# A change to a kernel

A Trainium2 kernel in raw Bass. Each change is traced through the code before it is run; then its result is given, and at the end why.

## The inputs

From the reference program:

~~~python
kernel_name = 'mk_macaron_d2_jaxref_r8_6f1f97'
~~~

The reference program's inputs, by name, type and shape:

~~~text
L0_attn_x: float32 [2, 512, 256]
L0_attn_w_qkv: float32 [256, 768]
L0_attn_w_out: float32 [256, 256]
L0_attn_ln_scale: float32 [16]
L0_attn_ln_bias: float32 [16]
L0_ffn_weight: float32 [256, 256]
L0_ffn_lora_A: float32 [8, 16, 256]
L0_ffn_lora_B: float32 [8, 256, 16]
L0_ffn_router_w: float32 [8, 256]
L1_attn_Wq: float32 [256, 256]
L1_attn_Wk: float32 [256, 256]
L1_attn_Wv: float32 [256, 256]
L1_attn_Wo: float32 [256, 256]
L1_attn_lambda_q1: float32 [8]
L1_attn_lambda_k1: float32 [8]
L1_attn_lambda_q2: float32 [8]
L1_attn_lambda_k2: float32 [8]
L1_attn_subln_weight: float32 [16]
L1_ffn_gate_w: float32 [32, 256]
L1_ffn_w1: float32 [32, 256, 176]
L1_ffn_w2: float32 [32, 176, 256]
L1_ffn_w3: float32 [32, 256, 176]
L1_ffn_sw1: float32 [256, 352]
L1_ffn_sw2: float32 [352, 256]
L1_ffn_sw3: float32 [256, 352]
~~~

## The kernel

This version passes the check below. Parts that the changes do not touch are left out, as marked.

~~~python
from contextlib import ExitStack
import concourse.bass as bass
from concourse import mybir
F32 = mybir.dt.float32
BF16 = mybir.dt.bfloat16
U32 = mybir.dt.uint32
ALU = mybir.AluOpType
ACT = mybir.ActivationFunctionType
AX_X = mybir.AxisListType.X
P = 128
B, N, D = 2, 512, 256
T = B * N // P
TB = N // P
C = D // P
# ... lines 15 to 18 left out
HD = 16
MU = 4
RUNS = [(0, 3, 0, 1), (3, 3, 0, 2), (6, 2, 0, 0)]
KPARTS = 5
LAMBDA_INIT = 0.8 - 0.6 * 2.718281828459045 ** (-0.3 * 12)
SCALE1 = 8.0 ** -0.5
# ... lines 25 to 32 left out
class Chain:
    def __init__(self, eng, sem):
        self.eng, self.sem, self.n = eng, sem, 0
    def link(self, ins):
        ins.then_inc(self.sem, 1)
        self.n += 1
        self.eng.wait_ge(self.sem, self.n)
def macaron_kernel(nc, d, out):
    ctx = ExitStack()
    with ctx:
        def sb(name, shape, dt=F32):
            return ctx.enter_context(nc.sbuf_tensor(name, shape, dt))
        def sem(name):
            return ctx.enter_context(nc.semaphore(name))
        parts = [nc.dram_tensor(f"parts{n}", [2, B, D // w, KPARTS, w, N], BF16, kind="Internal").ap()
                 for n, w in enumerate((HD, HD // 2))]
        xbuf = [nc.dram_tensor(f"xbuf{n}", [SLOTS, ROW], F32, kind="Internal").ap() for n in range(2)]
        y_dram = [nc.dram_tensor(f"y{n}", [B * N + 2 * P, D], F32, kind="Internal").ap() for n in range(2)]
        X = sb("X", [P, T, D])
        XN = sb("XN", [P, T, D])
        XT = sb("XT", [P, C, B * N])
        V = sb("V", [P, T, D])
# ... lines 55 to 61 left out
        stack_mem = sb("stack_mem", [P, 8192])
        e_mem = sb("e_mem", [P, 4096])
# ... lines 64 to 72 left out
        tok = sb("tok", [P, T])
        empty = sb("empty", [P, 2, ROW])
# ... lines 75 to 81 stand in the diff
        mv = sb("mv", [P, T, 2])
        rv = sb("rv", [P, T])
# ... lines 84 to 98 left out
        nm = sb("nm", [P, 2, TB, MU])
        nmr = sb("nmr", [P, TB, MU])
        one = sb("one", [P, 1])
        turn = sb("turn", [P, 1])
# ... lines 103 to 115 left out
        PS = ctx.enter_context(nc.psum_tensor("PS", [P, 8, 512], F32))
        KS = [stack_mem[:, 2048 * r:2048 * r + 1024].bitcast(BF16).rearrange("p (m t) -> p m t", m=MU) for r in range(4)]
        QS = [stack_mem[:, 2048 * r + 1024:2048 * r + 2048].bitcast(BF16).rearrange("p (m t) -> p m t", m=MU) for r in range(4)]
        E = [e_mem[:, 2048 * r:2048 * r + 2048].rearrange("p (m t) -> p m t", m=MU) for r in range(2)]
        Y4 = [stack_mem[:, 512 * r:512 * r + 512] for r in range(4)]
        SQ = [stack_mem[:, 2048 + 512 * r:2560 + 512 * r] for r in range(2)]
        R1 = [stack_mem[:, 3072 + 512 * r:3584 + 512 * r] for r in range(2)]
        xn_mem = XN[:, :, :].rearrange("p t d -> p (t d)")
        PT = [[mem.bitcast(BF16).rearrange("p (x t) -> p x t", x=4) for mem in three] for three in (
            (stack_mem[:, 4096:5120], stack_mem[:, 5120:6144], stack_mem[:, 6144:7168]),
# ... lines 126 to 132 stand in the diff
        ZF = e_mem[:, 2560:2560 + 512]
        Z = ZF.rearrange("p (t e r) -> p t e r", t=4, e=LE)
# ... lines 135 to 138 left out
        SRC = [take(stack_mem, TOPK * ROW).rearrange("p (k r) -> p k r", k=TOPK) for _ in range(2)]
# ... lines 140 to 153 left out
        HE = [[take(e_mem, INTER) for _ in range(2)] for _ in range(2)]
        GE = [[take(e_mem, INTER) for _ in range(2)] for _ in range(2)]
        rms = stack_mem[:, 0:4 * P].rearrange("p (k h) -> p k h", k=4)
# ... lines 157 to 170 stand in the diff
        rms_in rms_var rms_rstd
        g_logits g_shift g_exp g_mask g_pos g_weight g_copy g_scatter0 g_scatter1
        s_h s_silu s_g s_gt_psum s_gt s_out s_y y_stored
        e_xb0 e_xb1 e_xb2 e_xb3 e_w20 e_w21 e_w22 e_w23 e_meta e_xbt_psum e_xbt e_h e_silu e_g e_gt_psum e_gt e_out e_ob y_added stack_pad pool_turn sw13_in u0_masked u0_rec u1_rec u1_diff sp_mid u1_sp a0_full""".split()
        S = {n: sem(n) for n in names}
        stk = [sem(f"stack_in{r}") for r in range(4)]
        block = ctx.enter_context(nc.Block())
        def bc(ap, shape, dim):
            return ap.unsqueeze(dim).broadcast_to(shape)
# ... lines 180 to 186 stand in the diff
            sp.dma_start(LB[:, :], d["lb"]).then_inc(S["ffw_in"], 16)
            for dst, src in ((rope_c, "rope_c"), (rope_s, "rope_s"), (empty, "empty")):
                sp.dma_start(dst[:, :, :], d[src]).then_inc(S["const_in"], 16)
            sp.dma_start(WA[:, :, :], d["wa0"]).then_inc(S["attn0_in"], 16)
            for j, name in enumerate(("ln_scale", "ln_bias")):
                sp.dma_start(lnsb[:, j:j + 1], bc(d[name], [P // HD, HD], 0)).then_inc(S["attn0_in"], 16)
            sp.dma_start(SW2[:, :, :], d["sw2"]).then_inc(S["shared_in"], 16)
# ... lines 194 to 200 stand in the diff
                    sp.dma_start(xbuf[n].rearrange("(e s p) r -> p e s r", s=2, p=P)[:, :, s, :],
                                 bc(empty[:, s, :], [P, NE, ROW], 1)).then_inc(S["init_rows"], 16)
                sp.dma_start(y_dram[n][B * N:, :].rearrange("(s p) d -> p s d", p=P), empty[:, :, 0:D])\
                    .then_inc(S["init_rows"], 16)
# ... lines 205 to 211 stand in the diff
                    for h in range(C):
                        maps = slice(h * (P // w), (h + 1) * (P // w))
# ... lines 214 to 228 stand in the diff
                        sp.wait_ge(S["e_meta"], n * NE + e - NB + 1)
                        sp.wait_ge(S["e_xbt_psum"], n * NE + e - NB + 1)
# ... lines 231 to 241 left out
                        load(NB * h + k, k)
            def store_tiles(n):
# ... lines 244 to 275 stand in the diff
            max_rows(15, 3)
# ... lines 277 to 281 left out
            sp.dma_start(out.rearrange("b n d -> (b n) d"), y_dram[1][0:B * N, :]).then_inc(S["final_store"], 16)
            sp.wait_ge(S["final_store"], 16)
        @block.tensor
        def _(pe):
            mm = nc.tensor.matmul
            def transposes(turn, ready, value):
                for tt in range(4):
                    pe.wait_ge(ready, value(tt))
                    for c in range(C):
                        for h in range(2):
                            t = 2 * tt + h
                            o = c * 256 + h * P
                            last = nc.tensor.transpose(PS[:, tt, o:o + P], XN[:, t, c * P:(c + 1) * P], ident[:, :])
                    last.then_inc(S["xt_psum"], 1)
# ... lines 296 to 299 left out
            def ffn(n):
                ln_transposes(2 * n)
                for g in range(2):
                    if g:
                        pe.wait_ge(S["ff_done"], 2 * n + 1)
                    for i in range(4):
                        t = 4 * g + i
                        if i % 2 == 0:
                            pe.wait_ge(S["xt_ready"], 4 * LN_TURN[2 * n] + t // 2 + 1)
# ... lines 309 to 312 left out
                    pe.wait_ge(S["xt_ready"], 4 * LN_TURN[2 * n] + 4)
# ... lines 314 to 317 left out
                    for i in range(4):
                        last = mm(PS[:, 4 + i, 0:D], ZS[:, i * P:(i + 1) * P], LB[:, :],
                                  start=False, stop=True, skip_group_check=True)
# ... lines 321 to 327 stand in the diff
                    pe.wait_ge(S["xt_ready"], 4 * (2 + 4 * k) + tt + 1)
                    for h in range(2):
                        for c in range(C):
# ... lines 331 to 333 left out
            def attn0():
                ln_transposes(1)
                pe.wait_ge(S["attn0_in"], 48)
                for s in range(T + 3):
                    if s < T:
                        pe.wait_ge(S["xt_ready"], 4 + s // 2 + 1)
# ... lines 340 to 348 left out
                    if t >= 0:
                        pe.wait_ge(S["a0_norm"], t + 1)
                        pe.wait_ge(S["xt_ready"], 8)
# ... lines 352 to 356 left out
                        last.then_inc(S["sp_psum"], 1)
# ... lines 358 to 364 left out
                def turn_rows(u, b, fresh):
# ... lines 366 to 368 left out
                    for i in range(TB):
                        last = nc.tensor.transpose(PS[:, 6 + b, i * P:(i + 1) * P], OS[:, b, i * P:(i + 1) * P], ident[:, :])
# ... lines 371 to 377 stand in the diff
                                pe.wait_ge(S["u0_square"], 8 * u + 2 * j + hp - 1)
                            elif hp == 0:
                                pe.wait_ge(S["a0_full"], T)
                                pe.wait_ge(S["a0_rope"], T)
# ... lines 382 to 389 stand in the diff
                        if j >= 2:
# ... lines 391 to 406 left out
            def route(n):
                ln_transposes(3 + 2 * n)
                pe.wait_ge(S["shared_in"], 32)
                pe.wait_ge(S["sw13_in"], 16 * (n + 1))
                pe.wait_ge(S["xt_ready"], 4 * LN_TURN[3 + 2 * n] + 4)
# ... lines 412 to 455 left out
            def experts(n):
# ... lines 457 to 504 left out
                pe.wait_ge(S["w13_in"], 64)
# ... lines 506 to 516 left out
            def attn1():
                ln_transposes(4)
                pe.wait_ge(S["attn1_in"], 16)
                pe.wait_ge(S["xt_ready"], 4 * 5 + 4)
                for r in range(8):
                    b, x, half = r // 4, r // 2 % 2, r % 2
                    if r >= 2:
                        pe.wait_ge(S["sp_rest"], T + r - 1)
# ... lines 525 to 527 left out
                    last.then_inc(S["sp_psum"], 1)
                for t in range(T):
                    if t >= 2:
                        pe.wait_ge(S["a1_v"], t - 1)
# ... lines 532 to 544 stand in the diff
                    if not first:
                        pe.wait_ge(S["u1_rows"], w - 2)
                    for i in range(TB):
                        last = nc.tensor.transpose(MT[:, i * P:(i + 1) * P], mp[:, i, :, :].rearrange("p c m -> p (c m)"),
# ... lines 549 to 555 stand in the diff
                    last.then_inc(S["u1_av"], 1)
# ... lines 557 to 561 left out
                def unit(i4, u4, first=False, last=False):
# ... lines 563 to 566 left out
                    for j in range(TB):
                        if j == 1 and not final:
                            turn_maxima(u + 1, first and u4 < 2)
                        if j == 2 and not (first and u4 == 0):
                            if final:
                                pe.wait_ge(S["u1_rows"], u - 1)
# ... lines 573 to 589 stand in the diff
                            av(u, u4 % 2, j - 1)
                        elif not (first and u4 == 0):
# ... lines 592 to 603 stand in the diff
                    for u4 in range(4):
                        unit(i4, u4)
# ... lines 606 to 611 left out
            pe.wait_ge(S["const_in"], 16 * 8)
            pe.wait_ge(S["pool_const"], 4)
            pe.wait_ge(S["ffw_in"], 32)
# ... lines 615 to 624 left out
        @block.vector
# ... lines 626 to 634 stand in the diff
                ch.link(last)
                ch.link(v.tensor_scalar(rv[:, :], mv[:, :, 1], EPS, None, ALU.add))
                v.reciprocal(rv[:, :], rv[:, :]).then_inc(S["ln_var"], 1)
                dve.wait_ge(S["ln_rstd"], n + 1)
                for t in range(T):
# ... lines 640 to 646 stand in the diff
                    dve.wait_ge(S["ff_psum"], q + 1)
                    ch.link(v.tensor_reduce(m4[:, :], logits, AX_X, ALU.max))
                    v.tensor_tensor(el[:, :, :], logits, bc(m4[:, :], [P, 4, LE], 2), ALU.subtract)\
# ... lines 650 to 663 left out
                    v.tensor_tensor(Z, PS[:, 4:8, D:D + LE * RANK].rearrange("p t (e r) -> p t e r", e=LE),
                                    bc(g4[:, :, :], [P, 4, LE, RANK], 3), ALU.mult).then_inc(S["ff_z"], 1)
                    dve.wait_ge(S["ff_out"], q + 1)
                    x4 = X[:, 4 * g:4 * g + 4, :]
# ... lines 668 to 680 stand in the diff
                for s in range(T + 3):
                    if s < T:
                        r, i = s % 2, s % TB
# ... lines 684 to 696 left out
                    if 0 <= t < T:
# ... lines 698 to 702 left out
                        v.tensor_scalar(hs2[:, r, :], hs1[:, r, :], 1.0 / HD, None, ALU.mult).then_inc(S["a0_mean"], 1)
# ... lines 704 to 785 left out
            def weights(n, t):
                src = SRC[t % 2]
# ... lines 788 to 795 left out
            def shared(n):
# ... lines 797 to 802 left out
                def add(t):
# ... lines 804 to 816 left out
            def experts(n):
                def turned(e, k, fresh=False):
# ... lines 819 to 821 left out
                    v.tensor_copy(XBT[k % 2], PS[:, k % 2, :].rearrange("p (c s) -> p c s", c=C)).then_inc(S["e_xbt"], 1)
# ... lines 823 to 842 left out
                        step(NB * h + k, k, h)
# ... lines 844 to 853 stand in the diff
                v.tensor_reduce(m4[:, 1:2], lam[:, :], AX_X, ALU.add).then_inc(S["lam_sum"], 1)
                dve.wait_ge(S["lam_exp"], 1)
                ch.link(v.scalar_tensor_tensor(lam[:, 0:1], lam[:, 2:3], -LAMBDA_INIT, lam[:, 1:2], ALU.add, ALU.subtract))
                ch.link(v.tensor_scalar(subw[:, :], subw[:, :], 1.0 - LAMBDA_INIT, None, ALU.mult))
# ... lines 858 to 873 stand in the diff
                    v.reciprocal(rec[:, b, :, :], ot[:, :, :, HD]).then_inc(S["u1_rec"], 1)
                    dve.wait_ge(S["u1_rec"], u + 1)
                    v.tensor_tensor(amap[:, :, :, :], ot[:, :, :, 0:HD], bc(rec[:, b, :, :], [P, TB, MU, HD], 3), ALU.mult)\
# ... lines 877 to 879 left out
                    v.scalar_tensor_tensor(XN[:, TB * b:TB * b + TB, bass.ds(g * 32, 32)]
                                           .rearrange("p i (h e) -> p i h e", h=2),
                                           two[:, :, :, 1, :], lam[:, 0:1], two[:, :, :, 0, :], ALU.mult, ALU.add)\
                        .then_inc(S["u1_diff"], 1)
                def unit(i4, u4, first=False, last=False):
                    u = 4 * i4 + u4
# ... lines 886 to 894 stand in the diff
                    maximum(1, 1, x, True)
                for u4 in range(4):
                    unit(0, u4, first=True)
                with dve.Fori(1, 3) as i4:
                    for u4 in range(4):
                        unit(i4, u4)
                for u4 in range(4):
# ... lines 902 to 916 stand in the diff
                v.reciprocal(rms[:, 0:2, :], rms[:, 0:2, :]).then_inc(S["rms_var"], 1)
                dve.wait_ge(S["rms_rstd"], 1)
# ... lines 919 to 929 stand in the diff
            route(0)
# ... lines 931 to 935 left out
            experts(1)
# ... lines 937 to 947 stand in the diff
                evacuate_xt(LN_TURN[n])
            def ffn(n):
                layer_norm(2 * n)
                for g in range(2):
                    q = 2 * n + g
                    act.wait_ge(S["ff_shift"], q + 1)
                    act_fn(ep[:, :, 0:LE], el[:, :, :], ACT.Exp).then_inc(S["ff_exp"], 1)
                    act.wait_ge(S["ff_zt_psum"], q + 1)
                    act_fn(ZS, PS[:, 0, :], ACT.Copy).then_inc(S["ff_zt"], 1)
            def split_high(q, dst, full):
                act_fn(dst, full, ACT.Copy).then_inc(S["sp_high"], 1)
            def split_mid(q, r, dst, n):
                act.wait_ge(S["sp_rest"], q + 1)
                act_fn(dst, R1[r].rearrange("p (x t) -> p x t", x=n), ACT.Copy).then_inc(S["sp_mid"], 1)
            def attn0():
                layer_norm(1)
                act.wait_ge(S["attn0_in"], 48)
                for s in range(T + 4):
                    if s < T:
                        act.wait_ge(S["a0_proj"], s + 1)
                        act_fn(V[:, s, :], PS[:, 5 + 2 * (s % 2), 0:D], ACT.Copy).then_inc(S["a0_v"], 1)
                    t = s - 3
                    if 0 <= t < T:
                        act.wait_ge(S["sp_psum"], t + 1)
                        if t >= 2:
                            act.wait_ge(S["sp_rest"], t - 1)
# ... lines 974 to 979 left out
                    if 0 <= t < T:
# ... lines 981 to 983 left out
                        act_fn(SQ[t % 2], Y4[t % 4], ACT.Square).then_inc(S["a0_square"], 1)
                    t = s - 2
                    if 0 <= t < T:
# ... lines 987 to 989 left out
                        act_fn(hs4[:, t % 2, :], hs3[:, t % 2, :], ACT.Sqrt).then_inc(S["a0_rstd"], 1)
# ... lines 991 to 993 left out
                def output(u, b, fresh):
                    act.wait_ge(S["u0_av"], 4 * u + 4)
                    if not fresh:
                        act.wait_ge(S["u0_ot"], u - 1)
                    act_fn(OS[:, b, :], PS[:, 4 + b, :], ACT.Copy).then_inc(S["u0_os"], 1)
                def unit(g, b, first=False):
                    u = 2 * g + b
                    for j in range(TB):
                        for hp in range(2):
                            act.wait_ge(S["u0_scores"], 8 * u + 2 * j + hp + 1)
                            if not (first and b == 0):
                                act.wait_ge(S["u0_av"], 4 * u + j - 3)
                            act_fn(EJ[j][:, 2 * hp:2 * hp + 2, 0:N - j * P], PS[:, 2 * hp:2 * hp + 2, 0:N - j * P],
# ... lines 1007 to 1016 left out
            def route(n):
                layer_norm(3 + 2 * n)
                act.wait_ge(S["g_shift"], n + 1)
                act_fn(pe_[:, :, 0:NE], pe_[:, :, 0:NE], ACT.Exp).then_inc(S["g_exp"], 1)
            def shared(n):
                def copy_rows(t):
                    if t >= 2:
                        act.wait_ge(S[f"g_scatter{t % 2}"], (n * 4 + t // 2) * TOPK * 16)
                    act_fn(SRC[t % 2][:, :, 0:D], bc(XN[:, t, :], [P, TOPK, D], 1), ACT.Copy).then_inc(S["g_copy"], 1)
                def silu(t):
# ... lines 1027 to 1030 left out
                    act_fn(HSH[t % 2], PS[:, t % 2, 0:SI], ACT.Silu).then_inc(S["s_silu"], 1)
# ... lines 1032 to 1045 left out
            def experts(n):
# ... lines 1047 to 1059 left out
                def step(e, k, first=False):
                    before = k - 1 if k else NB - 1
                    for s in range(2):
# ... lines 1063 to 1065 left out
                        act_fn(HE[k % 2][s], PS[:, 2 + 2 * (k % 2) + s, 0:INTER], ACT.Silu).then_inc(S["e_silu"], 1)
# ... lines 1067 to 1078 left out
            def attn1():
                layer_norm(4)
                act.wait_ge(S["lam_sum"], 1)
                act_fn(lam[:, 1:3], m4[:, 0:2], ACT.Exp).then_inc(S["lam_exp"], 1)
                for r in range(9):
                    if r < 8:
                        act.wait_ge(S["sp_psum"], T + r + 1)
# ... lines 1086 to 1088 left out
                for t in range(T):
                    act.wait_ge(S["a1_v_psum"], t + 1)
                    act_fn(V[:, t, :], PS[:, 6 + t % 2, 0:D], ACT.Copy).then_inc(S["a1_v"], 1)
                def max_rows(w, first=False):
# ... lines 1093 to 1095 left out
                    act_fn(mr[:, :], MT, ACT.Copy).then_inc(S["u1_mr"], 1)
                def output(u, b, fresh=False):
                    act.wait_ge(S["u1_av"], 4 * u + 4)
                    if not fresh:
                        act.wait_ge(S["u1_ot"], u - 1)
                    act_fn(OS[:, b, :], PS[:, 6, :], ACT.Copy).then_inc(S["u1_os"], 1)
# ... lines 1102 to 1114 stand in the diff
                max_rows(0, True)
                for u4 in range(4):
                    unit(0, u4, first=True)
                with act.Fori(1, 3) as i4:
                    for u4 in range(4):
                        unit(i4, u4)
                for u4 in range(4):
                    unit(3, u4, last=True)
# ... lines 1123 to 1129 stand in the diff
            route(0)
            shared(0)
# ... lines 1132 to 1137 left out
        def _(pool):
# ... lines 1139 to 1145 left out
            pool.wait_ge(S["const_in"], 16 * 8)
# ... lines 1147 to 1150 left out
            p.memset(VA[:, :, :, :, HD:HD + 1], 1.0).then_inc(S["pool_const"], 4)
            def split_low(q, r, mid, low, n):
                pool.wait_ge(S["sp_mid"], q + 1)
                p.tensor_tensor(low, R1[r].rearrange("p (x t) -> p x t", x=n), mid, ALU.subtract).then_inc(S["sp_parts"], 1)
            def attn0():
                for s in range(T + 4):
                    if s < T:
                        r = s % 2
                        pool.wait_ge(S["a0_rope"], s + 1)
                        if s >= 4:
                            pool.wait_ge(S["sp_psum"], s - 3)
                        p.tensor_tensor(Y4[s % 4], RT1[r], RT2[r], ALU.add).then_inc(S["a0_sum"], 1)
# ... lines 1163 to 1172 left out
                def unit(g, b, first=False):
# ... lines 1174 to 1176 left out
                    src = V[:, TB * b:TB * b + TB, bass.ds(g * (MU * HD), MU * HD)].rearrange("p i (m e) -> p i m e", m=MU)
                    p.tensor_tensor(VA[:, b, :, :, 0:HD], src, one[:, :].unsqueeze(2).unsqueeze(3)
                                    .broadcast_to([P, TB, MU, HD]), ALU.mult).then_inc(S["u0_va"], 1)
                    for j in range(TB):
                        pool.wait_ge(S["u0_square"], 8 * u + 2 * j + 2)
                        diag = EJ[j][:, :, 0:P]
                        p.tensor_tensor(diag, diag, bc(mask[:, :], [P, MU, P], 1), ALU.mult).then_inc(S["u0_masked"], 1)
# ... lines 1184 to 1197 left out
            def experts(n):
                def add(e, k, first=False):
# ... lines 1200 to 1204 left out
                    p.tensor_tensor(turn[:, :], one[:, :], one[:, :], ALU.mult).then_inc(S["pool_turn"], 1)
                    for s in range(2):
                        p.indirect_dma_start(y_dram[n], bass.IndirectOffsetOnAxis(ap=meta_i[:, k, s:s + 1], axis=0),
                                             OB[k][:, s, :], None, bounds_check=B * N + 2 * P - 1, oob_is_err=True,
                                             compute_op=ALU.add).then_inc(S["y_added"], 16)
# ... lines 1210 to 1212 left out
                with pool.Fori(1, NE // NB) as h:
                    for k in range(NB):
                        add(NB * h + k, k)
            def attn1():
# ... lines 1217 to 1222 stand in the diff
                    src = V[:, TB * b:TB * b + TB, bass.ds(g * 32, 32)].rearrange("p i (m e) -> p i m e", m=2)
                    p.tensor_tensor(VA[:, b, :, 0:2, 0:HD], src, one[:, :].unsqueeze(2).unsqueeze(3).broadcast_to([P, TB, 2, HD]), ALU.mult).then_inc(S["u1_va"], 1)
                def split_maxima(w, par, first=False):
                    pool.wait_ge(S["u1_maxed"], 16 * w + 16)
# ... lines 1227 to 1229 left out
                    p.tensor_tensor(mp[:, :, 0, :], neg, bc(one[:, :], [P, TB, MU], 2), ALU.mult).then_inc(S["u1_sp"], 1)
# ... lines 1231 to 1233 left out
                    p.tensor_tensor(mp[:, :, 1, :], nmr[:, :, :], bc(one[:, :], [P, TB, MU], 2), ALU.mult).then_inc(S["u1_sp"], 1)
# ... lines 1235 to 1304 left out
~~~

## The check

Each version is built for the chip and then run in the instruction-level simulator with its race detector on. The run must end, and the outputs must be finite and agree with the reference within bounds. A version can fail by a data race, a semaphore race, a deadlock, NaN or inf, wrong values, a read of memory that it has not written, or a refusal by the build. The simulator fills memory that was never written with NaN and refuses most reads of bytes that still belong to an earlier tile.

## Change 1, to the kernel above

~~~diff
--- before.py
+++ after.py
@@ -75,7 +75,7 @@
         rope_c = sb("rope_c", [P, TB, HD])
         rope_s = sb("rope_s", [P, TB, HD])
         lnsb = sb("lnsb", [P, 2])
-        subw = sb("subw", [P, HD])
+        subw = sb("subw", [P, 1])
         lamv = sb("lamv", [P, 4, 8])
         lam = sb("lam", [P, 8])
         st = sb("st", [P, T, 6])
@@ -126,7 +126,7 @@
             (xn_mem[:, 0:1024], xn_mem[:, 1024:2048], e_mem[:, 2048:3072]))]
         FULL = [e_mem[:, 3072 + 512 * r:3584 + 512 * r] for r in range(2)]
         EJ = [mem.rearrange("p (m t) -> p m t", m=MU) for mem in
-              (e_mem[:, 0:2048], e_mem[:, 2048:4096], stack_mem[:, 4096:6144], stack_mem[:, 6144:8192])]
+              (e_mem[:, 0:2048], e_mem[:, 2048:4096], stack_mem[:, 0:2048], stack_mem[:, 2048:4096])]
         RT1 = [e_mem[:, 512 * r:512 * r + 512] for r in range(2)]
         RT2 = [e_mem[:, 1024 + 512 * r:1536 + 512 * r] for r in range(2)]
         ZS = e_mem[:, 2048:2048 + 512]
@@ -157,14 +157,16 @@
         POS = PS[:, 5, 0:T * NE].rearrange("p (t e) -> p t e", t=T)
         MT = PS[0:3 * MU, 7, 0:N // 2].bitcast(BF16)
         LOG = PS[:, 4, 0:T * NE].rearrange("p (t e) -> p t e", t=T)
-        STORED = 16 * B * C * (3 + KPARTS)
+        STORED = 16 * C * (3 + KPARTS)
         STACK = 16 * 2 * len(RUNS)
-        names = """x_in ffw_in attn0_in attn1_in shared_in w13_in const_in x_back lam_in
+        RING = [(start + x) % 3 for start in (0, 1, 2, 1) for x in range(16)]
+        LAST = [next(k for k in range(1, 8) if RING[y - k] == RING[y]) for y in range(64)]
+        names = """x_in0 x_in1 x_in2 x_in3 ffw_in attn0_in attn1_in shared_in w13_in const_in lam_in
         pool_const init_rows dve_self act_self pool_self final_store
         ln_var ln_rstd xn_ready xt_psum xt_ready
         ff_psum ff_shift ff_exp ff_z ff_zt_psum ff_zt ff_out ff_done
         a0_proj a0_v a0_rope a0_sum a0_mean a0_center a0_square a0_var a0_rstd a0_norm
-        sp_psum sp_high sp_rest sp_parts sp_stored
+        sp_psum sp_high sp_rest sp_parts sp_stored0 sp_stored1
         u0_scores u0_square u0_e u0_av u0_os u0_ot u0_rows u0_va
         att_ready wo_psum res_done
         a1_v_psum a1_v u1_max u1_maxed u1_split u1_mt u1_mr u1_mrow u1_scores u1_exp u1_av u1_os u1_ot u1_rows u1_va lam_sum lam_exp
@@ -180,7 +182,11 @@
         LN_TURN = [0, 1, 3, 4, 5, 7]
         @block.sync
         def _(sp):
-            sp.dma_start(X[:, :, :], d["x"].rearrange("(t p) d -> p t d", p=P)).then_inc(S["x_in"], 16)
+            def load_x(src):
+                for q in range(4):
+                    sp.dma_start(X[:, 2 * q:2 * q + 2, :], src[2 * P * q:2 * P * (q + 1), :].rearrange("(t p) d -> p t d", p=P))\
+                        .then_inc(S[f"x_in{q}"], 16)
+            load_x(d["x"])
             for dst, src in ((ident, "ident"), (mask, "mask"), (trif, "trif"), (slot0, "slot0"), (tok, "tok")):
                 sp.dma_start(dst[:, :], d[src]).then_inc(S["const_in"], 16)
             sp.dma_start(WF[:, :, :], d["wf"]).then_inc(S["ffw_in"], 16)
@@ -194,7 +200,7 @@
             sp.dma_start(GW[:, :, :], d["gw"]).then_inc(S["shared_in"], 16)
             for j, name in enumerate(("lq1", "lk1", "lq2", "lk2")):
                 sp.dma_start(lamv[:, j, :], bc(d[name], [P, 8], 0)).then_inc(S["lam_in"], 16)
-            sp.dma_start(subw[:, :], bc(d["subln"], [P, HD], 0)).then_inc(S["lam_in"], 16)
+            sp.dma_start(subw[:, :], bc(d["subln"], [P // HD, HD], 0)).then_inc(S["lam_in"], 16)
             sp.wait_ge(S["const_in"], 16 * 8)
             for n in range(2):
                 for s in range(2):
@@ -205,7 +211,14 @@
             q = NE * C * 2 * INTER // 4
             for j in range(4):
                 sp.dma_start(W13[:, j * q:(j + 1) * q], d["w13"][:, j * q:(j + 1) * q]).then_inc(S["w13_in"], 16)
-            def store_parts(n):
+            def load_stack(n, slot, g, b):
+                w = parts[n].shape[4]
+                for first, count, cq, ck in RUNS:
+                    for dst, x, c in ((QS, 0, cq), (KS, 1, ck)):
+                        src = parts[n][x, b, bass.ds(g * MU, MU), c:c + count, :, :]
+                        sp.dma_start(dst[slot][w * first:w * (first + count), :, :],
+                                     src.rearrange("m c i t -> (c i) m t")).then_inc(stk[slot], 16)
+            def first_stacks(n, units):
                 w = parts[n].shape[4]
                 for b in range(B):
                     sp.wait_ge(S["sp_parts"], T * n + 4 * (b + 1))
@@ -214,15 +227,10 @@
                         for x in range(2):
                             for slot in range(KPARTS if x else 3):
                                 sp.dma_start(parts[n][x, b, maps, slot, :, :], PT[b][slot % 3][:, 2 * x + h, :])\
-                                    .then_inc(S["sp_stored"], 16)
-                sp.wait_ge(S["sp_stored"], STORED * (n + 1))
-            def load_stack(n, slot, g, b):
-                w = parts[n].shape[4]
-                for first, count, cq, ck in RUNS:
-                    for dst, x, c in ((QS, 0, cq), (KS, 1, ck)):
-                        src = parts[n][x, b, bass.ds(g * MU, MU), c:c + count, :, :]
-                        sp.dma_start(dst[slot][w * first:w * (first + count), :, :],
-                                     src.rearrange("m c i t -> (c i) m t")).then_inc(stk[slot], 16)
+                                    .then_inc(S[f"sp_stored{b}"], 16)
+                    sp.wait_ge(S[f"sp_stored{b}"], STORED * (n + 1))
+                    for slot, g in units[b]:
+                        load_stack(n, slot, g, b)
             def experts(n):
                 def load(e, k, first=False):
                     if not (first and n == 0):
@@ -244,32 +252,27 @@
                 for t in range(T):
                     sp.wait_ge(S["s_y"], n * T + t + 1)
                     sp.dma_start(y_dram[n][t * P:(t + 1) * P, :], X[:, t, :]).then_inc(S["y_stored"], 16)
-            store_parts(0)
-            load_stack(0, 0, 0, 0)
-            load_stack(0, 1, 0, 1)
+            first_stacks(0, [[(2, 0)], [(3, 0)]])
             with sp.Fori(1, 4) as g:
                 for b in range(B):
                     sp.wait_ge(S["u0_scores"], 16 * g + 8 * b - 8)
-                    load_stack(0, b, g, b)
+                    load_stack(0, 2 + b, g, b)
             sp.wait_ge(S["wo_psum"], 4)
             sp.dma_start(SW13, d["sw13"]).then_inc(S["sw13_in"], 16)
             sp.dma_start(WA[:, :, :], d["wa1"]).then_inc(S["attn1_in"], 16)
             store_tiles(0)
             experts(0)
             sp.wait_ge(S["y_added"], 16 * 2 * NE)
-            sp.dma_start(X[:, :, :], y_dram[0][0:B * N, :].rearrange("(t p) d -> p t d", p=P))\
-                .then_inc(S["x_back"], 16)
-            store_parts(1)
+            load_x(y_dram[0])
             def max_rows(u, slot):
                 sp.wait_ge(S["u1_mr"], u + 1)
                 sp.dma_start(QS[slot][64:67, :, :], mr[:, :]).then_inc(S["u1_mrow"], 16)
-            for u in range(4):
-                load_stack(1, u, u // 2, u % 2)
+            first_stacks(1, [[(0, 0), (2, 1)], [(1, 0), (3, 1)]])
             max_rows(0, 0)
             max_rows(1, 1)
             with sp.Fori(0, 3) as i:
                 for r in range(4):
-                    sp.wait_ge(S["u1_scores"], 32 * i + 8 * r + 8)
+                    sp.wait_ge(S["u1_scores"], 64 * i + 16 * r + 16)
                     load_stack(1, r, 2 * i + 2 + r // 2, r % 2)
                     max_rows(4 * i + r + 2, (r + 2) % 4)
             max_rows(14, 2)
@@ -321,7 +324,7 @@
                     last.then_inc(S["ff_out"], 1)
             def attention_out(k):
                 if k:
-                    transposes(6, S["att_ready"], lambda tt: 1)
+                    transposes(6, S["att_ready"], lambda tt: tt + 1)
                 else:
                     transposes(2, S["u0_rows"], lambda tt: 8)
                 for tt in range(4):
@@ -371,7 +374,7 @@
                     last.then_inc(S["u0_ot"], 1)
                 def unit(g, b, first=False):
                     u = 2 * g + b
-                    pe.wait_ge(stk[b], STACK * (g + 1))
+                    pe.wait_ge(stk[2 + b], STACK * (g + 1))
                     for j in range(TB):
                         for hp in range(2):
                             if not (first and b == 0 and j == 0):
@@ -382,8 +385,8 @@
                                 pe.wait_ge(S["a0_v"], T)
                             for k in range(2):
                                 m = 2 * hp + k
-                                last = mm(PS[:, 2 * hp + k, 0:N - j * P], KS[b][:, m, j * P:(j + 1) * P],
-                                          QS[b][:, m, j * P:N], start=True, stop=True)
+                                last = mm(PS[:, 2 * hp + k, 0:N - j * P], KS[2 + b][:, m, j * P:(j + 1) * P],
+                                          QS[2 + b][:, m, j * P:N], start=True, stop=True)
                             last.then_inc(S["u0_scores"], 1)
                         if j == 3 and not (first and b == 0):
                             turn_rows(u - 1, 1 - b, first)
@@ -532,13 +535,14 @@
                     for c in range(C):
                         last = mm(PS[:, 6 + t % 2, 0:D], xt(c, t), WA[:, c, 2 * D:3 * D], start=(c == 0), stop=(c == C - 1))
                     last.then_inc(S["a1_v_psum"], 1)
-                def row_scores(w, slot, i4, x, fresh=False):
+                def row_scores(w, slot, i4, x, start=False):
                     i, m = x // MU, x % MU
                     if x == 0:
-                        pe.wait_ge(stk[slot], STACK * ((4 if slot < 2 else 0) + i4 + 1))
-                    if not fresh:
-                        pe.wait_ge(S["u1_maxed"], 16 * w + x - 1)
-                    mm(PS[:, 4 + x % 2, :], QS[slot][0:64, m, i * P:(i + 1) * P], KS[slot][0:64, m, :],
+                        pe.wait_ge(stk[slot], STACK * ((4 if slot >= 2 else 0) + i4 + 1))
+                    y = 16 * slot + x
+                    if not (start and y < LAST[y]):
+                        pe.wait_ge(S["u1_maxed"], 16 * w + x - LAST[y] + 1)
+                    mm(PS[:, 3 + RING[y], :], QS[slot][0:64, m, i * P:(i + 1) * P], KS[slot][0:64, m, :],
                        start=True, stop=True).then_inc(S["u1_max"], 1)
                 def turn_maxima(w, first=False):
                     pe.wait_ge(S["u1_split"], w + 1)
@@ -549,7 +553,7 @@
                                                    identb[:, :])
                     last.then_inc(S["u1_mt"], 1)
                 def av(u, b, j):
-                    pe.wait_ge(S["u1_exp"], 8 * u + 2 * j + 2)
+                    pe.wait_ge(S["u1_exp"], 16 * u + 4 * j + 4)
                     for m in range(MU):
                         last = mm(PS[32 * m:32 * m + 32, 6, :], VA[:, b, j, m // 2, :], E[j % 2][:, m, :],
                                   start=(j == 0), stop=(j == TB - 1), skip_group_check=True)
@@ -573,17 +577,14 @@
                             else:
                                 pe.wait_ge(S["u1_mr"], u + 2)
                             turn_rows(u - 1, (u4 + 1) % 2)
-                        for hp in range(2):
-                            if not (first and u4 == 0 and j == 0):
-                                pe.wait_ge(S["u1_exp"], 8 * u + 2 * j + hp - 1)
-                            for k in range(2):
-                                m = 2 * hp + k
-                                mm_ = mm(PS[:, 2 * hp + k, :], KS[u4][0:67, m, j * P:(j + 1) * P], QS[u4][0:67, m, :],
-                                         start=True, stop=True)
-                            mm_.then_inc(S["u1_scores"], 1)
+                        for m in range(MU):
+                            y = 16 * u4 + 4 * j + m
+                            if not (first and y < LAST[y]):
+                                pe.wait_ge(S["u1_exp"], 16 * u + 4 * j + m - LAST[y] + 1)
+                            mm(PS[:, RING[y], :], KS[u4][0:67, m, j * P:(j + 1) * P], QS[u4][0:67, m, :],
+                               start=True, stop=True).then_inc(S["u1_scores"], 1)
                             if not (last and u4 > 1):
-                                for k in range(2):
-                                    row_scores(u + 2, (u4 + 2) % 4, i4 + (u4 + 2) // 4, 4 * j + 2 * hp + k)
+                                row_scores(u + 2, (u4 + 2) % 4, i4 + (u4 + 2) // 4, 4 * j + m)
                         if j:
                             if j == 1 and not (first and u4 == 0):
                                 pe.wait_ge(S["u1_os"], u)
@@ -592,12 +593,12 @@
                             av(u - 1, (u4 + 1) % 2, 3)
                 pe.wait_ge(S["sp_rest"], T + 8)
                 pe.wait_ge(S["a1_v"], T)
-                pe.wait_ge(S["stack_pad"], 1)
                 for x in range(16):
-                    row_scores(0, 0, 0, x, x < 2)
+                    row_scores(0, 0, 0, x, True)
                 turn_maxima(0, True)
                 for x in range(16):
-                    row_scores(1, 1, 0, x)
+                    row_scores(1, 1, 0, x, True)
+                pe.wait_ge(S["stack_pad"], 1)
                 for u4 in range(4):
                     unit(0, u4, first=True)
                 with pe.Fori(1, 3) as i4:
@@ -626,9 +627,15 @@
         def _(dve):
             ch = Chain(dve, S["dve_self"])
             v = nc.vector
-            def layer_norm(n):
-                for t in range(T):
+            def stats(q):
+                for t in (2 * q, 2 * q + 1):
                     last = v.bn_stats(st[:, t, :], X[:, t, :])
+                return last
+            def layer_norm(n, loaded=0):
+                for q in range(0 if loaded else 3, 4):
+                    if loaded:
+                        dve.wait_ge(S[f"x_in{q}"], 16 * loaded)
+                    last = stats(q)
                 ch.link(last)
                 for t in range(T):
                     last = v.bn_aggr(mv[:, t, :], st[:, t, :])
@@ -640,7 +647,9 @@
                     v.tensor_scalar(XN[:, t, :], X[:, t, :], mv[:, t, 0:1], rstd[:, t:t + 1],
                                     ALU.subtract, ALU.mult).then_inc(S["xn_ready"], 1)
             def ffn(n):
-                layer_norm(2 * n)
+                layer_norm(2 * n, 0 if n else 1)
+                if n == 0:
+                    dve.wait_ge(S["pool_const"], 4)
                 for g in range(2):
                     q = 2 * n + g
                     logits = PS[:, 4:8, D + LE * RANK:FW]
@@ -668,13 +677,18 @@
                     ins = v.scalar_tensor_tensor(x4, PS[:, 4:8, 0:D], 0.5, x4, ALU.mult, ALU.add)
                     ins.then_inc(S["ff_done"], 1)
                     dve.wait_ge(S["ff_done"], q + 1)
+                    for pair in range(2 * g, 2 * g + 2 - g):
+                        stats(pair)
             def attention_out(k):
                 for tt in range(4):
                     dve.wait_ge(S["wo_psum"], 4 * k + tt + 1)
                     x2 = X[:, 2 * tt:2 * tt + 2, :]
-                    last = v.tensor_tensor(x2, PS[:, 4 + tt, :].rearrange("p (t d) -> p t d", t=2), x2, ALU.add)
-                last.then_inc(S["res_done"], 1)
-                dve.wait_ge(S["res_done"], k + 1)
+                    v.tensor_tensor(x2, PS[:, 4 + tt, :].rearrange("p (t d) -> p t d", t=2), x2, ALU.add)\
+                        .then_inc(S["res_done"], 1)
+                    if tt:
+                        dve.wait_ge(S["res_done"], 4 * k + tt)
+                        stats(tt - 1)
+                dve.wait_ge(S["res_done"], 4 * k + 4)
             def attn0():
                 layer_norm(1)
                 dve.wait_ge(S["const_in"], 16 * 8)
@@ -844,10 +858,8 @@
                 for k in range(NB):
                     step(NE - NB + k, k, NE // NB - 1, last=True)
             def attn1():
-                dve.wait_ge(S["x_back"], 16)
-                layer_norm(4)
+                layer_norm(4, 2)
                 dve.wait_ge(S["lam_in"], 80)
-                l4 = lamv[:, :, :].rearrange("p (a b) e -> p a b e", b=2)
                 ch.link(v.tensor_tensor(lam[:, :], lamv[:, 0, :], lamv[:, 1, :], ALU.mult))
                 ch.link(v.tensor_reduce(m4[:, 0:1], lam[:, :], AX_X, ALU.add))
                 ch.link(v.tensor_tensor(lam[:, :], lamv[:, 2, :], lamv[:, 3, :], ALU.mult))
@@ -858,16 +870,26 @@
                 for r in range(8):
                     x = r % 4
                     rest(T + r, r % 2, PS[:, 4 + r % 2:5 + r % 2, :], PT[r // 4][0][:, x:x + 1, :], 1)
-                dve.wait_ge(S["sp_stored"], 2 * STORED)
-                for r in range(4):
-                    last = v.memset(KS[r][64:96, :, :], 1.0)
-                last.then_inc(S["stack_pad"], 1)
-                def maximum(w, par, x, fresh=False):
+                def maximum(w, slot, x, fresh=False):
                     if x == 0 and not fresh:
                         dve.wait_ge(S["u1_split"], w - 1)
                     dve.wait_ge(S["u1_max"], 16 * w + x + 1)
-                    v.tensor_reduce(nm[:, par, x // MU, x % MU:x % MU + 1], PS[:, 4 + x % 2, :], AX_X, ALU.max, negate=True)\
-                        .then_inc(S["u1_maxed"], 1)
+                    v.tensor_reduce(nm[:, slot % 2, x // MU, x % MU:x % MU + 1], PS[:, 3 + RING[16 * slot + x], :],
+                                    AX_X, ALU.max, negate=True).then_inc(S["u1_maxed"], 1)
+                def squares(b, g0, g1):
+                    t0, t1, h0, h1 = TB * b, TB * b + TB, 2 * g0, 2 * g1
+                    x = XN[:, t0:t1, h0 * HD:h1 * HD]
+                    size = TB * (h1 - h0) * HD
+                    a, b_ = (stack_mem[:, o:o + size].rearrange("p (t d) -> p t d", t=TB) for o in (512, 1536))
+                    ch.link(v.tensor_scalar(a, x, 4e18, -4e18, ALU.min, ALU.max))
+                    v.tensor_tensor(a, a, a, ALU.mult)
+                    ch.link(v.tensor_scalar(b_, x, 2.0 ** -40, 1e18, ALU.mult, ALU.min))
+                    ch.link(v.tensor_scalar(b_, b_, -1e18, None, ALU.max))
+                    ch.link(v.tensor_tensor(b_, b_, b_, ALU.mult))
+                    for k, sq in enumerate((a, b_)):
+                        last = v.tensor_reduce(rms[:, k, :].rearrange("p (t h) -> p t h", t=T)[:, t0:t1, h0:h1],
+                                               sq.rearrange("p t (h e) -> p t h e", e=HD), AX_X, ALU.add)
+                    ch.link(last)
                 def rows(u, b, g):
                     dve.wait_ge(S["u1_ot"], u + 1)
                     ot = PS[:, 7, :].rearrange("p (i m e) -> p i m e", i=TB, m=MU)
@@ -886,9 +908,12 @@
                     for j in range(TB):
                         if not (last and u4 > 1):
                             for k in range(4):
-                                maximum(u + 2, u4 % 2, 4 * j + k)
+                                maximum(u + 2, (u4 + 2) % 4, 4 * j + k)
                         if j == 2 and not (first and u4 == 0):
                             rows(u - 1, (u4 + 1) % 2, 2 * i4 + (u4 - 1) // 2)
+                            if last and u4 > 1:
+                                dve.wait_ge(S["u1_diff"], u)
+                                squares(*((1, 0, 7) if u4 == 2 else (0, 0, 8)))
                 for x in range(16):
                     maximum(0, 0, x, True)
                 for x in range(16):
@@ -902,15 +927,8 @@
                     unit(3, u4, last=True)
                 rows(15, 1, 7)
                 dve.wait_ge(S["u1_diff"], 16)
+                squares(1, 7, 8)
                 flat = XN[:, :, :].rearrange("p t d -> p (t d)")
-                a, b_ = e_mem[:, 0:2048], e_mem[:, 2048:4096]
-                v.tensor_scalar(a, flat, 4e18, -4e18, ALU.min, ALU.max)
-                ch.link(v.tensor_scalar(b_, flat, 2.0 ** -40, 1e18, ALU.mult, ALU.min))
-                ch.link(v.tensor_scalar(b_, b_, -1e18, None, ALU.max))
-                v.tensor_tensor(a, a, a, ALU.mult)
-                ch.link(v.tensor_tensor(b_, b_, b_, ALU.mult))
-                v.tensor_reduce(rms[:, 0, :], a.rearrange("p (h e) -> p h e", e=HD), AX_X, ALU.add)
-                ch.link(v.tensor_reduce(rms[:, 1, :], b_.rearrange("p (h e) -> p h e", e=HD), AX_X, ALU.add))
                 v.tensor_scalar(rms[:, 2, :], rms[:, 1, :], 3.4028235e38 * 2.0 ** -80, None, ALU.is_le)
                 v.tensor_scalar(rms[:, 0, :], rms[:, 0, :], 1.0 / HD, EPS, ALU.mult, ALU.add)
                 ch.link(v.tensor_scalar(rms[:, 1, :], rms[:, 1, :], 1.0 / HD, 1e-30, ALU.mult, ALU.add))
@@ -919,11 +937,11 @@
                 ch.link(v.scalar_tensor_tensor(rms[:, 3, :], rms[:, 1, :], 2.0 ** -40, rms[:, 0, :], ALU.mult, ALU.min))
                 ch.link(v.tensor_tensor(rms[:, 3, :], rms[:, 3, :], rms[:, 2, :], ALU.mult))
                 x3 = flat.rearrange("p (h e) -> p h e", e=HD)
-                ch.link(v.tensor_tensor(x3, x3, bc(rms[:, 3, :], [P, P, HD], 2), ALU.mult))
-                v.tensor_tensor(x3, x3, bc(subw[:, :], [P, P, HD], 1), ALU.mult).then_inc(S["att_ready"], 1)
+                for q in range(4):
+                    h = slice(32 * q, 32 * q + 32)
+                    v.tensor_tensor(x3[:, h, :], x3[:, h, :], bc(rms[:, 3, h], [P, 32, HD], 2), ALU.mult)\
+                        .then_inc(S["att_ready"], 1)
                 attention_out(1)
-            dve.wait_ge(S["x_in"], 16)
-            dve.wait_ge(S["pool_const"], 4)
             ffn(0)
             attn0()
             ffn(1)
@@ -937,11 +955,11 @@
         @block.scalar
         def _(act):
             act_fn = nc.scalar.activation
-            def evacuate_xt(turn):
+            def evacuate_xt(turn, scale=1.0):
                 for tt in range(4):
                     act.wait_ge(S["xt_psum"], 4 * turn + tt + 1)
-                    act_fn(XT[:, :, tt * 256:(tt + 1) * 256], PS[:, tt, :].rearrange("p (c t) -> p c t", c=C), ACT.Copy)\
-                        .then_inc(S["xt_ready"], 1)
+                    act_fn(XT[:, :, tt * 256:(tt + 1) * 256], PS[:, tt, :].rearrange("p (c t) -> p c t", c=C), ACT.Copy,
+                           scale=scale).then_inc(S["xt_ready"], 1)
             def layer_norm(n):
                 act.wait_ge(S["ln_var"], n + 1)
                 act_fn(rstd[:, :], rv[:, :], ACT.Sqrt).then_inc(S["ln_rstd"], 1)
@@ -1102,13 +1120,13 @@
                 def unit(i4, u4, first=False, last=False):
                     u = 4 * i4 + u4
                     for j in range(TB):
-                        for hp in range(2):
-                            act.wait_ge(S["u1_scores"], 8 * u + 2 * j + hp + 1)
-                            if not (first and u4 == 0 and j < 2):
-                                act.wait_ge(S["u1_av"], 4 * u + j - 1)
-                            act_fn(E[j % 2][:, 2 * hp:2 * hp + 2, :], PS[:, 2 * hp:2 * hp + 2, :], ACT.Exp, scale=SCALE1)\
+                        if not (first and u4 == 0 and j < 2):
+                            act.wait_ge(S["u1_av"], 4 * u + j - 1)
+                        for m in range(MU):
+                            act.wait_ge(S["u1_scores"], 16 * u + 4 * j + m + 1)
+                            act_fn(E[j % 2][:, m, :], PS[:, RING[16 * u4 + 4 * j + m], :], ACT.Exp, scale=SCALE1)\
                                 .then_inc(S["u1_exp"], 1)
-                            if j == 1 and hp == 0 and not (last and u4 == 3):
+                            if j == 1 and m == 1 and not (last and u4 == 3):
                                 max_rows(u + 1)
                         if j == 0 and not (first and u4 == 0):
                             output(u - 1, (u4 + 1) % 2, first and u4 <= 2)
@@ -1123,7 +1141,7 @@
                 output(15, 1)
                 act.wait_ge(S["rms_var"], 1)
                 act_fn(rms[:, 0:2, :], rms[:, 0:2, :], ACT.Sqrt).then_inc(S["rms_rstd"], 1)
-                evacuate_xt(6)
+                evacuate_xt(6, subw[:, 0:1])
             ffn(0)
             attn0()
             ffn(1)
@@ -1217,6 +1235,11 @@
                 for r in range(8):
                     x = r % 4
                     split_low(T + r, r % 2, PT[r // 4][1][:, x:x + 1, :], PT[r // 4][2][:, x:x + 1, :], 1)
+                for r in range(4):
+                    if r == 2:
+                        pool.wait_ge(S["sp_stored0"], 2 * STORED)
+                    last = p.memset(KS[r][64:96, :, :], 1.0)
+                last.then_inc(S["stack_pad"], 1)
                 def stage_v(u, b, g, fresh):
                     if not fresh:
                         pool.wait_ge(S["u1_av"], 4 * u - 4)
~~~

### Trace

1. Hunks in order.
- `subw` becomes [P, 1].
- `EJ[2]`, `EJ[3]` move to stack_mem 0:2048 and 2048:4096. `EJ[0]`, `EJ[1]` stay at e_mem 0:2048 and 2048:4096.
- `STORED` loses its factor B. `RING` and `LAST` are new. `x_in`, `x_back` become `x_in0..3`, and `sp_stored` becomes `sp_stored0/1`.
- `load_x` loads X in four DMAs. The subln load broadcasts to P // HD copies.
- `store_parts` becomes `first_stacks`, which stores and then loads stacks per b. The attn0 stacks move to slots 2 and 3, and the attn1 scores waits are recounted.
- PE: `att_ready` is tt + 1, `stk[2 + b]`, ring banks for scores (0..2) and row scores (3..5), `u1_exp` counted per map, and a later `stack_pad` wait.
- DVE: `stats` is issued early, `res_done` is per tt, `maximum` reads ring banks, `squares` works piecewise, `att_ready` comes in quarters, and the pad memset leaves.
- ACT: an Exp per map, and `evacuate_xt` with a scale. Pool: the pad memset with a `sp_stored0` wait.

2. Counts of the store semaphores. B = 2, C = 2, KPARTS = 5. Per b the loop issues 2 (h) × (3 + 5) = 16 DMAs, which is 256. `STORED` = 16·2·8 = 256. For n = 1 the target is 512. The totals agree. Each semaphore is waited on only at a full total.

3. Stack semaphores. STACK = 16·2·3 = 96. Attn0 uses slots 2 and 3 for g = 0..3, four times each, so PE waits 96(g + 1). In attn1, `row_scores` adds 4 when slot >= 2, giving 96·5 first, and slots 0 and 1 start at 96. The counts match.

4. Does the attn0 load into slot 2 overwrite unsaved parts? Slot 2 is stack_mem 4096:6144, and `PT[0]` is stack_mem 4096:7168. SP waits `sp_stored0` >= 256 before `load_stack(0, 2, 0, 0)`. Slot 3 (6144:8192) follows `sp_stored1`. Both are closed by `sp.wait_ge(S[f"sp_stored{b}"], STORED * (n + 1))`.

5. EJ[2] against `Y4` (stack_mem 0:2048), and EJ[3] against `SQ` and `R1` (2048:4096). PE waits `a0_full` >= 8 and `a0_rope` >= 8 before the first scores, so the normalisation has passed. `R1[1]` is last read by Pool's `split_low`. Whether PE's j = 3 scores come after an `av` that needs `u0_masked` depends on left-out lines after `if j >= 2:`. That part stays undecided and is not relied on.

6. EJ[1] = e_mem 2048:4096. `PT[1][2]` is `e_mem[:, 2048:3072]`, the low part of b = 1. Who keeps ACT's Exp at u = 0, j = 1 away from it? Formerly PE waited on `stk[0]`, whose load came after `sp.wait_ge(S["sp_stored"], STORED * (n + 1))`, covering the stores of both b. That covered the whole of e_mem.

7. The same path now, by hand. SP at b = 0: wait `sp_parts` >= 4; 16 stores; wait `sp_stored0` >= 256; six DMAs into slot 2, raising `stk[2]` to 96. SP at b = 1: wait `sp_parts` >= 8; 16 stores, those of slot 2 reading `PT[1][2]`; wait `sp_stored1` >= 256; load slot 3.
- PE `unit(0, 0, first=True)` waits `stk[2 + b]` = `stk[2]` >= 96 only, then `a0_full`, `a0_rope` and `a0_v`, each at T. None of these comes from the b = 1 stores.
- For j = 1 PE waits `u0_square` >= 1 and 2, counts that belong to the unit's score processing and not to SP.
- ACT at j = 1 waits `u0_scores` >= 3. The `u0_av` wait is skipped by `not (first and b == 0)`. It then writes `EJ[1][:, 0:2, 0:384]`. With m strided by 512, this is e_mem 2048:2432 and 2560:2944, inside `PT[1][2]`.

8. Could another line order these? The DMA reads are signalled only through `sp_stored1`. The old name is gone from the table, so a left-out wait on `sp_stored` could not build. The printed waiter on `sp_stored1` is SP itself, followed by `load_stack(0, 3, 0, 1)`, whose `stk[3]` is first awaited in unit (0, 1). A wait on `sp_parts` in left-out lines would order Pool's write of `PT[1][2]` but not the DMA's read. The slot 2 loads are also issued before the b = 1 stores, and the Trainium skill's DMA page gives completion only by semaphore, not by issue from one queue. The read and the Exp write are therefore unordered.

9. Is the overlap real in time? `sp_parts` reaches 8 only at the end of the split pipeline, after `a0_full` has reached 8. The 16 stores then need about 2 µs of fixed cost at least. ACT reaches j = 1 after three pairs of score matmuls if slot 2 is already in. The Exp can land while the stores read, so K parts of b = 1 may also go wrong.

10. The same question for attn1: `E[1]` is e_mem 2048:4096. Before unit 0, PE runs `row_scores(1, 1, 0, x, True)`, which waits `stk[1]`, loaded after `sp_stored1` >= 512. That orders the stores there.

11. Ring. Starts 0, 1, 2, 1. y = 48 is bank 1, last used at 46, so LAST = 2. y = 50 is bank 0, last at 45, so LAST = 5. y = 0 looks back to 62 (bank 0), so LAST = 2. The wait 16u + x − LAST + 1 counts precisely the reader of that use. DVE and ACT index the same RING entry. Max banks 3..5 stay clear of score banks 0..2, `av` bank 6 and bank 7.

12. Pad memset on Pool. `KS[r]` for r = 0, 1 covers the free `Y4`/`SQ`/`R1` regions in part. `KS[1]` is stack_mem 2048:3072, clear of `R1`. For r = 2, 3 the wait `sp_stored0` >= 512 covers `PT[0]`. However, `KS[r][64:96]` shares partition 64 upward with no run if the stacks use 8 rows × 8 parts = 64, so loads stay in 0:64. PE waits `stack_pad` before the 67-row scores, but the mask row DMA writes `QS`, a different half. This closes.

13. Tail. `res_done` counts 4k + tt and `stats(tt - 1)` waits for that pair; `layer_norm` supplies the last pair. `att_ready` in quarters of 32 heads equals two t tiles, matching tt + 1. The scale in `evacuate_xt` is a [P, 1] operand, which the Trainium skill's ScalarE page allows, and channel p of either c maps to p mod 16.

14. Weighing. The finding of steps 6 to 8 holds on every schedule as a missing order: ACT's write of `EJ[1]` in the first attn0 unit against the b = 1 store DMAs reading `PT[1][2]`. It is met well before anything in attn1. The race detector is expected to report it as a data race before values are compared.

Verdict before the run: it fails with a data race (chance of passing: 6 in 100).

### Result

The version failed with a data race.

~~~text
RaceCondition: Single-core race (core 0)
WRITE(e_mem) without proper synchronization with prior op READ(e_mem) that updates sp_stored1 to 48, but this WRITE only waited on sp_stored1 >= 0. The prior op is SDMA packets on HWDGE queue of SP (qSPDynamicHW) engines 0,1,2,3,4,5,6,7 (#58 on engine 0).
Prior Instruction I-114 :  SP DMACopy out=[dt.bfloat16@parts0_set+671744:[[40960, 8], [512, 16], [1, 512]]] in=[dt.bfloat16@e_mem_set+4096:[[8192, 128], [1, 1], [1, 512]]] queue=qSPDynamicHW mode=Copy oob_is_err=True cce_op=AluOpType.bypass single_packet=False ant_dge_precooked=False  update:S[sp_stored1]+=16
Current Instruction I-6337 : ACT Activation wait:S[u0_scores]>=3 out=[dt.float32@e_mem_set+2048:[[4096, 128], [512, 2], [1, 384]]] in=[dt.float32@PS_set:[[4096, 128], [512, 2], [1, 384]], 0, 1, 0] func=ActivationFunctionType.Square  update:S[u0_square]++1
~~~

## Trying a fix

Steps 6 to 8 found this: prior I-114 reads `PT[1][2]` and takes `sp_stored1` to 48; current I-6337 is ACT's write of `EJ[1]`. ACT must wait for `STORED` there; waiting on PE for `stk[3]` would hold back j = 0 too unless placed inside the loop.

~~~diff
--- before.py
+++ after.py
@@ -1019,4 +1019,6 @@
                     for j in range(TB):
                         for hp in range(2):
+                            if first and b == 0 and j == 1 and hp == 0:
+                                act.wait_ge(S["sp_stored1"], STORED)
                             act.wait_ge(S["u0_scores"], 8 * u + 2 * j + hp + 1)
                             if not (first and b == 0):
~~~

At 256 all 16 stores of b = 1 have landed, and SP issued them after `sp_parts` reached 8, so Pool's reads of `R1` precede `EJ[3]` as well. SP itself waits for 256 before the second round raises `sp_stored1`, so the count is safe. No cycle appears: ACT's split work precedes the wait. The main risk is a second fault in attn1 or its tail, hidden until now, such as a left-out wait on `res_done`. Chance of passing: 77 in 100.

The patched version failed with a data race.

~~~text
RaceCondition: Serialization hazard (Pool instruction with Q7 core 4 writing SBUF partitions 64-79 then Pool instruction with Q7 core 0 writing SBUF partitions 64-79): the earlier instruction is Pool instruction #231 and engine Pool is only synchronized with Pool instructions through #229 when the current instruction issues; two Q7 cores both reading, or both writing, the same 16 SBUF partitions at the same time can corrupt data and hang the Pool engine (seen on trn2 hardware). Make the Pool engine wait for the earlier instruction's completion before it issues the current one.
Earlier instruction:
I-8255 :  PL TensorTensor wait:S[sp_mid]>=16 out=[dt.bfloat16@e_mem_set+5632:[[8192, 128], [1, 512]]] in=[dt.float32@stack_mem_set+3584:[[8192, 128], [1, 512]], dt.bfloat16@XN_set+3584:[[4096, 128], [1, 512]]] op=AluOpType.subtract  update:S[sp_parts]++1
Current instruction:
[cut]
~~~

### A second try, on top of the first

The first fault is gone: the run passes the `EJ[1]` write and stops in attn1 at another one that it hid. Prior I-8255, Pool #231, is the last `split_low`, with `sp_mid` at 16 and all 128 partitions, so core 4 writes 64-79. The current instruction is cut; core 0 writing 64-79 fits the moved `p.memset(KS[r][64:96, :, :], 1.0)`, as cores count from the start partition, 64. Change 1 moved this memset to Pool, where program order does not hold the cores apart. Pool is synchronized only through #229, so it must wait for `sp_parts` at T + 8 = 16. The same slip follows the loop: the next full-height Pool instruction, such as the `VA` write, puts core 4 back on 64-79 while core 0 may still fill; a wait on `stack_pad` closes that side.

~~~diff
--- before.py
+++ after.py
@@ -1238,4 +1238,5 @@
                     x = r % 4
                     split_low(T + r, r % 2, PT[r // 4][1][:, x:x + 1, :], PT[r // 4][2][:, x:x + 1, :], 1)
+                pool.wait_ge(S["sp_parts"], 2 * T)
                 for r in range(4):
                     if r == 2:
@@ -1243,4 +1244,5 @@
                     last = p.memset(KS[r][64:96, :, :], 1.0)
                 last.then_inc(S["stack_pad"], 1)
+                pool.wait_ge(S["stack_pad"], 1)
                 def stage_v(u, b, g, fresh):
                     if not fresh:
~~~

The count 2 * T = 16 is the one SP awaits for b = 1 of the second round, so all sixteen `split_low` have finished before the first memset. The four memsets use the same cores on the same partitions; the last one's increment then holds Pool until they are done. Neither wait needs anything issued later, so no deadlock follows. What remains is a further hidden fault in the ring, `squares` or the scaled tail, which no run has reached. Chance of passing: 77 in 100.

The patched version passed the check.

The run of the first patch confirms the `sp_stored1` wait for its pair. The passing run bears out the missing order before the pad memset, which was read from the start partition because the message's current instruction is cut. The patched version passes in the simulator; it was not run on a chip. It cures both faults and keeps the change. Given up: overlap of ACT's work from j = 1 of unit (0, 0) with the stores of b = 1, and Pool's overlap around the pads. The wait on `stack_pad` was never tested alone, so its need is unproven by a run.

## Why change 1 failed

Two rules decide the case. As step 8 says, a DMA's completion is known from its semaphore, at the full count, not by issue from one queue. Before the change, `stk[0]` followed one wait for the stores of both b, so `EJ[1]`, at the same bytes, was protected.

The second run gives the other rule, from the message and the Trainium skill's GPSIMD page: program order on Pool does not keep one Q7 core behind another. Two cores that both read or both write the same 16 partitions need a wait that covers the earlier instruction's completion, or an explicit drain, between them. Before the change the pads were filled by DVE, so no Pool instruction started at partition 64 there. Waiting for all `split_low` before the pads supplies the order; the wait on `stack_pad` gives it to whatever full-height Pool work follows.

A chip would be exposed to the first fault too: nothing orders the DMA's read against ACT's write, so squares of scores could be stored as parts. Not run.

The trace in hindsight. The forecast was right, by a true cause. Steps 6 to 8 decided it, with the right bytes, the skipped `u0_av` wait and the missing `sp_stored1` order.

Step 6, "ACT's Exp at u = 0, j = 1" (the word Exp returns in 8 and 9), is false: the message prints `func=ActivationFunctionType.Square`.



Step 12, "This closes", is false: it checked bytes and stores but not the Q7 cores, and the second run stopped at the pads. It also says the pads cover "`Y4`/`SQ`/`R1` regions in part"; `KS[1]` is 2048:3072 and `R1` starts at 3072, as its next sentence says. Its "mask row DMA" is the DMA in `max_rows`, whose source is `mr`, not `mask`.

Step 5 left a point open on left-out lines. Its doubt about `R1` under `EJ[3]` stays open for the failing version; in the patched version the `sp_stored1` wait settles it, since SP issues those stores after `sp_parts` has reached 8.

To carry over. When one wait for all store DMAs is split per batch so that loads can start earlier, list every buffer the later batches still read, and check that each engine overwriting an alias of it is ordered, directly or through a chain, after that batch's completion.
